# A change to a kernel

A Trainium2 kernel in Tile. Each change is traced through the code before it is run; then its result is given, and at the end why.

## The inputs

From the reference program:

~~~python
kernel_name = 'mk_adaln_ffn_d1_seqx_r2_fff9f0'
~~~

The reference program's inputs, by name, type and shape:

~~~text
x: float32 [4, 1024, 512]
cond_256: float32 [4, 128]
L0_cond_q_right: float32 [4, 128]
L0_cond_spectral_gate: float32 [1, 1, 1, 128]
L0_ffn_gate_w: float32 [8, 512]
L0_ffn_fc1_w: float32 [8, 2048, 512]
L0_ffn_fc1_b: float32 [8, 1, 2048]
L0_ffn_fc2_w: float32 [8, 2048, 512]
L0_ffn_fc2_b: float32 [8, 1, 512]
~~~

## The kernel

This version passes the check below. Parts that the changes do not touch are left out, as marked.

~~~python
from contextlib import ExitStack
import concourse.bass as bass
import concourse.tile as tile
from concourse import mybir
from concourse.ap import dram_disjoint_views
from concourse.masks import make_identity, make_upper_triangular
from concourse._compat import with_exitstack
F32 = mybir.dt.float32
BF16 = mybir.dt.bfloat16
F16 = mybir.dt.float16
I32 = mybir.dt.int32
AF = mybir.ActivationFunctionType
ALU = mybir.AluOpType
AX = mybir.AxisListType
PSUM = bass.MemoryType.PSUM
P = 128
D = 512
NJ = 4
E = 8
K = 2
H = 2048
N = 4096
NT = N // P
CAP = K * (N // E)
NS = E * CAP // P
HALF = 512
PER = HALF // P
NG = 4
HG = H // NG
HB = HG // 2
NHC = H // P
DB = D // 2
EPS = 1e-8
CW = 32
QT = P // CW
SIGN_L = ((1, -1, -1, -1), (1, 1, -1, 1), (1, 1, 1, -1), (1, -1, 1, 1))
SIGN_R = ((1, 1, 1, 1), (-1, 1, -1, 1), (-1, 1, 1, -1), (-1, -1, 1, 1))
@with_exitstack
def kernel_body(
    ctx: ExitStack,
    tc: tile.TileContext,
    x: bass.AP,
# ... lines 43 to 50 left out
):
    nc = tc.nc
    V = nc.vector
    const = ctx.enter_context(tc.tile_pool(name="const", bufs=1))
    wpool = ctx.enter_context(tc.tile_pool(name="wpool", bufs=2))
    wsum = ctx.enter_context(tc.tile_pool(name="wsum", bufs=1))
    dram = ctx.enter_context(tc.tile_pool(name="dram", bufs=1, space=bass.MemoryType.DRAM))
    choice = dram.tile([N, 4], F32, name="choice")
    q_sb = const.tile([P, 33 + NJ * E], F32, name="q_sb")
    gw_sb = q_sb[:, 33:].rearrange("p (i e) -> p i e", e=E)
    b1_sb = const.tile([P, E, NHC], F32, name="b1_sb")
    nc.sync.dma_start(q_sb, small)
    nc.scalar.dma_start(b1_sb, b1)
    ident = const.tile([P, P], F32, name="ident")
    picked = const.tile([P, NT, 4], F32, name="picked")
    M = const.tile([P, NJ, NJ], F32, name="M")
    slot_tok = const.tile([P, NS], I32, name="slot_tok")
    slot_add = const.tile([P, NS], I32, name="slot_add")
    slot_cho = const.tile([P, NS], I32, name="slot_cho")
    def load_w1(k):
        e, g = divmod(k, NG)
        w = wpool.tile([P, 2, 2, 2, HB], F32, tag="w1", name=f"w1_{k}")
        nc.sync.dma_start(w, w1[e, g])
        return w
    def load_w2(k):
        e, g = divmod(k, NG)
        w = wpool.tile([P, 2, 2, D], F32, tag="w2", name=f"w2_{k}")
        nc.sync.dma_start(
            w, w2[e, g * HG : (g + 1) * HG, :].rearrange("(a c p) d -> p a c d", p=P, c=2)
        )
        return w
    def sums(pool, tag, k, shape, b11, b12, b21, b22, minus=False):
        t = [pool.tile(shape, F32, tag=f"{tag}{i}", name=f"{tag}{i}_{k}") for i in range(4)]
        G = nc.gpsimd
        steps = [
            lambda: G.tensor_tensor(t[0], b12, b11, ALU.subtract),
            lambda: G.tensor_tensor(t[1], b22, t[0], ALU.subtract),
            lambda: G.tensor_tensor(t[2], *((b12, b22) if minus else (b22, b12)), ALU.subtract),
            lambda: G.tensor_tensor(t[3], b21, t[1], ALU.subtract),
        ]
        return [b11, b21, b22, t[3], t[0], t[1], t[2]], steps
    def left1(k, w):
        s = [wsum.tile([P, 2, HB], F32, tag=f"s{i}", name=f"s{i}_{k}") for i in range(4)]
        G = nc.gpsimd
        steps = [
            lambda: G.tensor_tensor(s[0], w[:, 1, 0], w[:, 1, 1], ALU.add),
            lambda: G.tensor_tensor(s[1], s[0], w[:, 0, 0], ALU.subtract),
            lambda: G.tensor_tensor(s[2], w[:, 0, 0], w[:, 1, 0], ALU.subtract),
            lambda: G.tensor_tensor(s[3], w[:, 0, 1], s[1], ALU.subtract),
        ]
        return [w[:, 0, 0], w[:, 0, 1], s[3], w[:, 1, 1], s[0], s[1], s[2]], steps
    HS = HALF // 2
    def left_sub(k, n, block):
        G = nc.gpsimd
        t = wsum.tile([P, 4, P], F32, tag=f"sub{n}", name=f"sub{n}_{k}")
        def b(m, c):
            return block[:, c, m * P : (m + 1) * P]
        steps = [
            lambda: G.tensor_tensor(t[:, 0], b(1, 0), b(1, 1), ALU.add),
            lambda: G.tensor_tensor(t[:, 1], t[:, 0], b(0, 0), ALU.subtract),
            lambda: G.tensor_tensor(t[:, 2], b(0, 0), b(1, 0), ALU.subtract),
            lambda: G.tensor_tensor(t[:, 3], b(0, 1), t[:, 1], ALU.subtract),
        ]
        return [b(0, 0), b(0, 1), t[:, 3], b(1, 1), t[:, 0], t[:, 1], t[:, 2]], steps
    def right_sub(pool, e, n, block):
        t = pool.tile([P, 4, HS], F32, tag=f"xsub{n}", name=f"xsub{n}_{e}")
        def b(c, h):
            return block[:, c, h * HS : (h + 1) * HS]
        steps = [
            lambda: V.tensor_tensor(t[:, 0], b(0, 1), b(0, 0), ALU.subtract),
            lambda: V.tensor_tensor(t[:, 1], b(1, 1), t[:, 0], ALU.subtract),
            lambda: V.tensor_tensor(t[:, 2], b(1, 1), b(0, 1), ALU.subtract),
            lambda: V.tensor_tensor(t[:, 3], b(1, 0), t[:, 1], ALU.subtract),
        ]
        return [b(0, 0), b(1, 0), b(1, 1), t[:, 3], t[:, 0], t[:, 1], t[:, 2]], steps
    def right2(k, w):
        return sums(
            wsum,
            "t",
            k,
            [P, 2, DB],
            w[:, 0, :, :DB],
            w[:, 0, :, DB:],
            w[:, 1, :, :DB],
            w[:, 1, :, DB:],
            minus=True,
        )
    KE = K * E
    TG = 16
    GROUPS = NT // TG
    TC = 8
    BIG = 1.5 * 2.0**23
    PT = CAP // P
    WIDE = 40.0
    with ExitStack() as rctx:
        rctx.enter_context(tc.manual_schedule())
        rp = rctx.enter_context(tc.tile_pool(name="rp", bufs=1))
        xp = rctx.enter_context(tc.tile_pool(name="xp", bufs=GROUPS * NJ))
        gp = rctx.enter_context(tc.tile_pool(name="gp", bufs=2))
        oh = rctx.enter_context(tc.tile_pool(name="oh", bufs=2))
        rps = rctx.enter_context(tc.tile_pool(name="rps", bufs=2, space=PSUM))
        tps = rctx.enter_context(tc.tile_pool(name="tps", bufs=1, space=PSUM))
        def bank(pool, tag, n=""):
            return pool.tile([P, 512], F32, tag=tag, name=f"{tag}{n}")
        xb = {}
        for g in range(GROUPS):
            for j in range(NJ):
                xb[g, j] = xp.tile([P, QT, TG * CW], F32, tag="xb", name=f"xb{g}_{j}")
                nc.sync.dma_start(xb[g, j], xt[g, j])
        w1_next, w2_next = load_w1(0), load_w2(0)
        sign = rp.tile([P, 2, NJ, NJ], F32, name="sign")
# ... lines 162 to 167 left out
        eps = rp.tile([P, 1], F32, name="eps")
        V.memset(eps, EPS)
        PK = 2
        Gw = rp.tile([P, PK, NJ, CW], F32, name="Gw")
        V.memset(Gw, 0.0)
        make_identity(nc, ident)
        upper = rp.tile([P, P], BF16, name="upper")
        make_upper_triangular(nc, upper, 1.0, diag=False)
        ones = rp.tile([P, P], BF16, name="ones")
        nc.gpsimd.memset(ones, 1.0)
        def iota(shape, pattern, base, mult, name):
            i = rp.tile(shape, I32, name=name + "_i")
            nc.gpsimd.iota(i, pattern=pattern, base=base, channel_multiplier=mult)
            return i
        MID = N // 2
        TILES = [P, E, PT]
# ... lines 184 to 195 left out
        SUM = 4
        PAD = TG - SUM
        cnt = [
            [rp.tile([P, PAD + TG + 1, KE], BF16, name=f"cnt{g}_{i}") for i in range(3)]
# ... lines 200 to 205 left out
        ss = rp.tile([P, 2], F32, name="ss")
        sq = rp.tile([P, 2, NJ], F32, name="sq")
        for s in range(2):
            nc.scalar.activation(sq[:, s], q4[:, s, 0, :], AF.Square, accum_out=ss[:, s : s + 1])
        rt = rp.tile([P, 2], F32, name="rt")
        nc.scalar.activation(rt, ss, AF.Sqrt, bias=eps)
        LR = rp.tile([P, 2, NJ, NJ], F32, name="LR")
        V.tensor_tensor(LR, q4, sign, ALU.mult)
        CUBE = [P, NJ, NJ, NJ]
        prod = rp.tile(CUBE, F32, name="prod")
# ... lines 216 to 222 left out
        GC = [P, NJ, E, NJ]
        gprod = rp.tile(GC, F32, name="gprod")
# ... lines 225 to 230 left out
        G = rp.tile([P, NJ, E], F32, name="G")
        V.tensor_reduce(G, gprod, AX.X, ALU.add)
        rr = rp.tile([P, 2], F32, name="rr")
        V.reciprocal(rr, rt)
        rt2 = rp.tile([P, 2], F32, name="rt2")
# ... lines 236 to 238 left out
        norm = rp.tile([P, 1], F32, name="norm")
# ... lines 240 to 243 left out
        rev = rp.tile([P, E], F32, name="rev")
        V.tensor_copy(rev, rev_i)
        mid = (P - 1) / 2
        lane = rp.tile([P, P, TC, K], F16, name="lane")
        tile_no = rp.tile([P, E, PT, TC, K], F16, name="tile_no")
        for k in range(K):
            lane_f = rp.tile([P, P], F32, name=f"lane_f{k}")
# ... lines 251 to 258 left out
            tile_f = rp.tile(TILES, F32, name=f"tile_f{k}")
# ... lines 260 to 266 left out
        tok_f = rp.tile([P, NT], F32, name="tok_f")
        V.tensor_copy(tok_f, tok_i)
        tok_no = rp.tile([P, NT, K], F16, name="tok_no")
        V.tensor_copy(tok_no, tok_f.unsqueeze(2).to_broadcast([P, NT, K]))
        place = rp.tile([P, PT], F32, name="place")
# ... lines 272 to 275 left out
        second = rp.tile([P, NT], F32, name="second")
        rank_first = rp.tile([P, NT, K], F32, name="rank_first")
        tok_ps = bank(tps, "tok_ps")[:, : K * NS].rearrange("p (k s) -> p k s", k=K)
        BK = TG // PK
# ... lines 280 to 293 left out
        def turned(g):
            t = gp.tile([P, BK, CW], F32, tag="lt", name=f"lts{g}")
            V.transpose(t.rearrange("p t w -> p (t w)"), lt_ps[g])
            lg[g] = t[:, :, : PK * E].rearrange("p b (s e) -> p s b e", s=PK)
        def choose(g):
            ts = slice(g * TG, (g + 1) * TG)
            mask = cnt[g][0][:, PAD : PAD + TG].rearrange("p t (k e) -> p t k e", k=K)
            def over_e(a):
                return a.unsqueeze(2).to_broadcast(T8)
            mx = gp.tile([P, TG], F32, tag="mx", name=f"mx{g}")
            V.tensor_reduce(mx.rearrange("p (s b) -> p s b", s=PK), lg[g], AX.X, ALU.max)
            d = gp.tile(T8, F32, tag="d", name=f"d{g}")
# ... lines 306 to 313 left out
            ex = gp.tile(T8, F32, tag="ex", name=f"ex{g}")
            nc.scalar.activation(ex, d, AF.Exp)
            q = gp.tile(T8, F32, tag="q", name=f"q{g}")
            V.scalar_tensor_tensor(q, d, 0.0, revb, ALU.is_equal, ALU.mult)
            for k in range(K):
# ... lines 319 to 321 left out
                if k == 0:
                    V.scalar_tensor_tensor(ex, mask[:, :, 0, :], -2.0, ex, ALU.mult, ALU.add)
                    V.tensor_reduce(second[:, ts], ex, AX.X, ALU.max)
                    q = gp.tile(T8, F32, tag="q", name=f"q1{g}")
# ... lines 326 to 352 left out
        def places(g):
            each = [P, TG, K]
            r = gp.tile([P, TG, KE], F32, tag="r", name=f"r{g}")
# ... lines 356 to 358 left out
            loc = gp.tile(each, F32, tag="loc", name=f"loc{g}")
            V.tensor_reduce(loc, r.rearrange("p t (k e) -> p t k e", k=K), AX.X, ALU.add)
            h = gp.tile(each, F32, tag="h", name=f"h{g}")
            V.tensor_scalar(h, loc, 1.0 / P, BIG, ALU.mult, ALU.add)
            V.tensor_scalar(h, h, BIG, None, ALU.subtract)
            lo = gp.tile(each, F16, tag="lo", name=f"lo{g}")
            hi = gp.tile(each, F16, tag="hi", name=f"hi{g}")
# ... lines 366 to 370 left out
        A, W = {}, {}
        def one_hots(g, c, hi, lo, parts=1, by_tile=True):
# ... lines 373 to 377 left out
            B = oh.tile(of_tile, F16, tag="B", name=f"B{g}_{c}")
            W[g, c] = oh.tile(of_tile, F16, tag="W", name=f"W{g}_{c}")
            A[g, c] = oh.tile([P, P, TC * K], F16, tag="A", name=f"A{g}_{c}")
            V.tensor_tensor(B, tile_no, hi.unsqueeze(1).to_broadcast(of_tile), ALU.is_equal)
            if by_tile:
                for t in range(TC):
# ... lines 384 to 387 left out
                    )
            else:
                V.tensor_tensor(W[g, c], B, tok.unsqueeze(1).to_broadcast(of_tile), ALU.mult)
            n = TC * K // parts
            for i in range(parts):
                part = slice(i * n, (i + 1) * n)
                V.tensor_tensor(
                    A[g, c][:, :, part],
                    lane[:, :, part],
                    lo[:, part].unsqueeze(1).to_broadcast([P, P, n]),
                    ALU.is_equal,
                )
        def tokens(g, c):
            for t in range(TC):
                for k in range(K):
                    nc.tensor.matmul(
                        tok_ps[:, k, :],
                        lhsT=A[g, c][:, :, t * K + k],
                        rhs=W[g, c][:, :, t * K + k],
                        start=g == 0 and c == 0 and t == 0 and k == 0,
                        stop=g == GROUPS - 1 and c == TG // TC - 1 and t == TC - 1,
                        skip_group_check=True,
                    )
        last = GROUPS - 1
# ... lines 412 to 426 left out
        total = rp.tile([P, KE], F32, name="total")
# ... lines 428 to 431 left out
        SE = [P, E, PT]
        placed = place.unsqueeze(1).to_broadcast(SE)
        left = [rp.tile(SE, F32, name=f"left{k}") for k in range(K)]
        has = rp.tile([P, K, E, PT], F32, name="has")
        any_ = rp.tile(SE, F32, name="any")
        has0 = has[:, 0]
        def of_e(k):
            return total[:, k * E : (k + 1) * E].unsqueeze(2).to_broadcast(SE)
        Q = nc.gpsimd
        Q.tensor_tensor(left[0], of_e(0), placed, ALU.subtract)
        Q.tensor_scalar(has0, left[0], 0.5, None, ALU.is_ge)
        Q.tensor_scalar(has[:, 1], has0, -1.0, 1.0, ALU.mult, ALU.add)
        Q.tensor_tensor(left[1], of_e(1), placed, ALU.add)
        Q.tensor_scalar(left[1], left[1], CAP - 0.5, None, ALU.is_ge)
        Q.tensor_tensor(any_, has0, left[1], ALU.add)
        Q.tensor_scalar(any_, any_, 0.5, -float(N), ALU.is_ge, ALU.mult)
        at = places(last)
        one_hots(last, 0, *at, parts=2)
        tokens(last, 0)
        one_hots(last, 1, *at, parts=2, by_tile=False)
        tokens(last, 1)
        any_ = any_.rearrange("p e s -> p (e s)")
        tok = rp.tile([P, K, NS], F32, name="tok")
        V.tensor_tensor(tok, tok_ps, has.rearrange("p k e s -> p k (e s)"), ALU.mult)
        tokf = rp.tile([P, NS], F32, name="tokf")
# ... lines 457 to 459 left out
        den = rp.tile([P, NT], F32, name="den")
        V.tensor_scalar(den, second, 1.0, None, ALU.add)
        V.reciprocal(picked[:, :, 0], den)
        V.tensor_tensor(picked[:, :, 1], second, picked[:, :, 0], ALU.mult)
        V.tensor_copy(picked[:, :, 2:], rank_first)
        t = rp.tile([P, NS], F32, name="t")
        V.tensor_scalar(t, tokf, -(P - 1) / 2, 1.0 / P, ALU.add, ALU.mult)
        V.tensor_scalar(t, t, BIG, None, ALU.add)
        V.tensor_scalar(t, t, BIG, None, ALU.subtract)
        u = rp.tile([P, NS], F32, name="u")
        V.scalar_tensor_tensor(u, t, -float(P), tokf, ALU.mult, ALU.add)
        V.scalar_tensor_tensor(u, u, float(NT), t, ALU.mult, ALU.add)
        V.tensor_copy(slot_cho, u)
    hp = ctx.enter_context(tc.tile_pool(name="hp", bufs=1))
    vp = ctx.enter_context(tc.tile_pool(name="vp", bufs=1))
    xdp = ctx.enter_context(tc.tile_pool(name="xdp", bufs=2))
    xtp = ctx.enter_context(tc.tile_pool(name="xtp", bufs=1))
    xgp = ctx.enter_context(tc.tile_pool(name="xgp", bufs=1))
    op = ctx.enter_context(tc.tile_pool(name="op", bufs=1))
    ap = ctx.enter_context(tc.tile_pool(name="ap", bufs=1))
    sp = ctx.enter_context(tc.tile_pool(name="sp", bufs=2))
    ps_x = ctx.enter_context(tc.tile_pool(name="ps_x", bufs=1, space=PSUM))
    ps_1 = ctx.enter_context(tc.tile_pool(name="ps_1", bufs=4, space=PSUM))
    ps_2 = ctx.enter_context(tc.tile_pool(name="ps_2", bufs=3, space=PSUM))
    SLOTS = CAP // P
    LEFT, RIGHT = slice(0, DB), slice(DB, D)
    STORED = (0, 1, 4, 5, 2, 3, 6, 7)
    NK = E * NG
    LAG = 2
    slots_of = [xgp.tile([P, PER, D], F32, name=f"rows{half}") for half in range(2)]
    def gather(e, st, src, at):
        t = slots_of[at // PER][:, at % PER]
        s = e * SLOTS + st
        nc.gpsimd.indirect_dma_start(
            out=t,
            out_offset=None,
            in_=src,
            in_offset=bass.IndirectOffsetOnAxis(ap=slot_tok[:, s : s + 1], axis=0),
        )
        return t
    def bank1(name):
        return ps_1.tile([P, HALF], F32, tag="p1", name=name)
    beside = [hp.tile([P, 4, 2, HALF], F32, name=f"beside{i}") for i in range(2)]
    unused = [hp.tile([P, 2, HALF], F32, name=f"hidden{i}") for i in range(3)]
    stored, turned_of = {}, {}
    out_of = dram_disjoint_views(out, SLOTS)
    class Rows:
        def __init__(self, e):
            self.e = e
            self.c = sp.tile([P, SLOTS, 4], F32, tag="c", name=f"c_{e}")
            self.w = sp.tile([P, SLOTS], F32, tag="w", name=f"w_{e}")
            self.rows = [None] * SLOTS
        def gather_choice(self, st):
            s = self.e * SLOTS + st
            nc.gpsimd.indirect_dma_start(
                out=self.c[:, st, :],
                out_offset=None,
                in_=choice,
                in_offset=bass.IndirectOffsetOnAxis(ap=slot_cho[:, s : s + 1], axis=0),
            )
        def gather_rows(self, st):
            assert self.e == E - 1 or STORED.index(st) in turned_of[self.e + 1]
            self.rows[st] = gather(self.e, st, out, STORED.index(st))
        def weights(self):
            mine = sp.tile([P, SLOTS, K], F32, tag="mine", name=f"mine_{self.e}")
            V.tensor_scalar(mine, self.c[:, :, K:], float(E - self.e), None, ALU.is_equal)
            V.tensor_tensor(mine, mine, self.c[:, :, :K], ALU.mult)
            V.tensor_reduce(self.w, mine, AX.X, ALU.add)
        def weigh(self, st, acc, columns=slice(0, D)):
            r = self.rows[st][:, columns]
            V.scalar_tensor_tensor(r, acc, self.w[:, st : st + 1], r, ALU.mult, ALU.add)
        def scatter(self, st):
            s = self.e * SLOTS + st
            stored.setdefault(self.e, set()).add(st)
            nc.gpsimd.indirect_dma_start(
                out=out_of[st],
                out_offset=bass.IndirectOffsetOnAxis(ap=slot_add[:, s : s + 1], axis=0),
                in_=self.rows[st],
                in_offset=None,
                bounds_check=N - 1,
                oob_is_err=False,
            )
        def store(self, st, acc):
            if self.e == E - 1:
                self.weigh(st, acc)
                self.scatter(st)
                return
            nc.scalar.activation(acc, acc, AF.Copy, scale=self.w[:, st : st + 1])
            r = self.rows[st]
            nc.gpsimd.tensor_tensor(r, acc, r, ALU.add)
            self.scatter(st)
    class Slots:
        def __init__(self, e):
            self.e = e
            self.a = xdp.tile([P, NJ, HALF], F32, tag="xa", name=f"xa_{e}")
            self.c = xtp.tile([P, 2, HALF], F32, tag="xc", name=f"xc_{e}")
            self.b = xdp.tile([P, 2, HALF], F32, tag="xb", name=f"xb_{e}")
            self.rotated = 0
        def gather(self, half):
            for st in range(half * PER, (half + 1) * PER):
                gather(self.e, st, x, st)
        def gather_ahead(self, t, half, st):
            s = self.e * SLOTS + half * PER + st
            nc.gpsimd.indirect_dma_start(
                out=t,
                out_offset=None,
                in_=xq,
                in_offset=bass.IndirectOffsetOnAxis(ap=slot_tok[:, s : s + 1], axis=0),
            )
        def exchange(self, t, half, at, b):
            assert self.e == 1 or all(
                STORED[half * PER + st] in stored[self.e - 2] for st in range(at, at + t.shape[1])
            )
            for q in range(QT):
                nc.sync.dma_start(
                    slots_of[half][
                        q * CW : (q + 1) * CW, at : at + t.shape[1], b * P : (b + 1) * P
                    ],
                    t[b * CW : (b + 1) * CW, :, q * P : (q + 1) * P],
                )
        def arrive(self, half, part):
            n = PER if half == 0 else 2
            t = self.a if half == 0 else self.b
            at = part // 2 * n
            if part % 2 == 0:
                return [
                    lambda st=st: self.gather_ahead(t[:, st], half, at + st) for st in range(n)
                ]
            return [lambda b=b: self.exchange(t, half, at, b) for b in range(QT)]
        def turn_squares(self, half, j, t):
            V.transpose(
                t.rearrange("p (a w) -> p a w", w=CW),
                slots_of[half].rearrange("p s (q j w) -> p j (s q) w", q=QT, j=NJ)[:, j],
            )
            if j == NJ - 1:
                for st in range(PER):
                    turned_of.setdefault(self.e, set()).add(half * PER + st)
        def steps(self, half):
            bank = {}
            def squares(j):
                bank[j] = self.bank(half, j, ps_x, "xps")
                self.turn_squares(half, j, bank[j])
# ... lines 602 to 609 left out
        def of(self, half, i):
            return self.a[:, i] if half == 0 else (self.c[:, i] if i < 2 else self.b[:, i - 2])
        def bank(self, half, j, pool, tag):
            return pool.tile([P, HALF], F32, tag=tag, name=f"xps_{self.e}_{half}_{j}")
        def transpose(self, half, j, st, t):
            nc.tensor.transpose(
                t[:, st * P : (st + 1) * P], slots_of[half][:, st, j * P : (j + 1) * P], ident
            )
        def add(self, half, i, j, t):
            self.rotated += i == NJ - 1
            self.weighted(self.of(half, i), i, j, t)
        def weighted(self, to, i, j, t):
            if j == 0:
                nc.scalar.activation(to, t, AF.Copy, scale=M[:, i, 0:1])
            else:
                V.scalar_tensor_tensor(to, t, M[:, i, j : j + 1], to, ALU.mult, ALU.add)
        def factors(self):
            return sums(
                xtp,
                "x",
                self.e,
                [P, 2, HALF],
                self.a[:, :2],
                self.c,
                self.a[:, 2:],
                self.b,
            )
# ... lines 637 to 639 left out
    def turn(n=1):
        for _ in range(n):
            if background:
                background.pop(0)()
        if fetches:
            fetches.pop(0)()
    def product2(out, st0, factors, n, first, tiles=range(2)):
        for m in tiles:
            for c in range(2):
                nc.tensor.matmul(
                    out[m] if isinstance(out, list) else out[:, m],
                    lhsT=factors[0][n][:, c, (st0 + m) * P : (st0 + m + 1) * P],
                    rhs=factors[1][n][:, c, :],
                    start=first and c == 0 and (m == 0 or isinstance(out, list)),
                    stop=c == 1,
                    skip_group_check=True,
                )
        if st0 + 2 == PER and 1 in tiles and n in (2, 4, 5):
            unused.append(factors[0][n])
            if n == 2 and waiting:
                background.insert(0, waiting.pop())
    waiting = []
    def chain(k):
        h11, h22, h21, r12 = (beside[k % 2][:, i] for i in range(4))
        s1, s2 = unused.pop(0), unused.pop(0)
        hidden[k] = [h11, h21, None, h22, s1, s2, r12]
        def last():
            hidden[k][2] = s4 = unused.pop(0)
            V.tensor_tensor(s4, h21, s2, ALU.subtract)
        background[:0] = [
            lambda: V.scalar_tensor_tensor(s1, r12, 0.0, h22, ALU.max, ALU.add),
            lambda: V.tensor_tensor(s2, s1, h11, ALU.subtract),
            lambda: V.scalar_tensor_tensor(r12, r12, 0.0, h11, ALU.max, ALU.subtract),
        ]
        (waiting if k else background).append(last)
    hidden = {}
    def relu(h):
        nc.scalar.activation(h, h, AF.Relu)
    def within(out, subs, n, i, first=False):
        nc.tensor.matmul(
            out,
            lhsT=subs[0][n][i],
            rhs=subs[1][n][i],
            start=first,
            stop=True,
            skip_group_check=True,
        )
    def layer1(k, factors, subs):
        e, g = divmod(k, NG)
        lo, hi = (b1_sb[:, e, g * 4 + 2 * a : g * 4 + 2 * a + 2] for a in range(2))
        h = beside[k % 2]
        h11, h22, h21, r12 = (h[:, i] for i in range(4))
        A, B = slice(0, HS), slice(HS, HALF)
        a = [bank1(f"a{m}_{k}") for m in range(2)]
        def half(out, m, n, first):
            for c in range(2):
                nc.tensor.matmul(
                    out,
                    lhsT=factors[0][n][:, c, m * P : (m + 1) * P],
                    rhs=factors[1][n][:, c, :],
                    start=first and c == 0,
                    stop=c == 1,
                    skip_group_check=True,
                )
        for m in range(2):
            half(a[m], m, 0, True)
            nc.scalar.activation(h11[:, m], a[m], AF.Identity, bias=lo[:, m : m + 1])
            yield
        for m in range(2):
            half(a[m], m, 5, False)
            nc.scalar.activation(r12[:, m], a[m], AF.Identity, bias=lo[:, m : m + 1])
            if m == 1:
                nc.scalar.activation(h21[:, m], a[m], AF.Identity, bias=hi[:, m : m + 1])
            yield
        def singles(bank, n, first=False):
            within(bank[:, A], subs, n, 1, first)
            within(bank[:, B], subs, n, 2)
        def both(bank, n, o, i, first=False):
            within(bank[:, A], subs, n, i, first)
            within(bank[:, B], subs, o, i)
        def add(two, m, half, bank):
            to = two[:, :, m, half]
            V.tensor_tensor(to, bank.rearrange("p (n s) -> p n s", n=2), to, ALU.add)
        def add_twice(two, bank):
            to = two[:, :, :, B]
            term = bank.rearrange("p (n s) -> p n s", n=2).unsqueeze(2).to_broadcast([P, 2, 2, HS])
            V.tensor_tensor(to, term, to, ALU.add)
        def add_to_both(two, m, half, term):
            to = two[:, :, m, half]
            V.tensor_tensor(to, term.unsqueeze(1).to_broadcast([P, 2, HS]), to, ALU.add)
        def add_pair(one, bank):
            V.tensor_tensor(one[:, 0], bank, one[:, 0], ALU.add)
        two = h[:, 0:3:2]
        t, u = bank1(f"t1_{k}"), bank1(f"u1_{k}")
        singles(a[0], 6)
        nc.scalar.activation(h21[:, 0], a[0], AF.Identity, bias=hi[:, 0:1])
        both(t, 1, 6, 0, True)
        add(two, 0, A, t)
        yield
        both(t, 1, 6, 5)
        add(two, 0, B, t)
        both(u, 1, 6, 4, True)
        add_twice(two, u)
        yield
        both(t, 1, 6, 6)
        add(two, 1, B, t)
        singles(u, 1, True)
        add_pair(h11, u)
        yield
        both(t, 1, 6, 3)
        add(two, 1, A, t)
        relu(h11)
        yield
        nc.scalar.activation(h22[:, 1], h21[:, 1], AF.Copy)
        two = h[:, 1:4:2]
        b, t4 = bank1(f"b_{k}"), bank1(f"t4_{k}")
        singles(b, 4, True)
        V.tensor_tensor(h22[:, 0], b, h21[:, 0], ALU.add)
        within(t4[:, A], subs, 4, 0, True)
        add_to_both(two, 0, A, t4[:, A])
        yield
        within(t4[:, A], subs, 4, 5)
        within(t4[:, B], subs, 4, 4)
        add_to_both(two, 0, B, t4[:, A])
        to = two[:, :, :, B]
        term = t4[:, B].unsqueeze(1).unsqueeze(1).to_broadcast([P, 2, 2, HS])
        V.tensor_tensor(to, term, to, ALU.add)
        yield
        three = h[:, 2:4]
        t, u = bank1(f"t3_{k}"), bank1(f"u3_{k}")
        singles(b, 2)
        within(t4[:, A], subs, 4, 6)
        add_to_both(two, 1, B, t4[:, A])
        both(t, 3, 2, 0, True)
        add_pair(r12, b)
        add(three, 0, A, t)
        yield
        within(t4[:, A], subs, 4, 3)
        add_to_both(two, 1, A, t4[:, A])
        relu(h22)
        both(t, 3, 2, 5)
        add(three, 0, B, t)
        both(u, 3, 2, 4, True)
        add_twice(three, u)
        yield
        both(t, 3, 2, 6)
        add(three, 1, B, t)
        singles(u, 3, True)
        add_pair(h21, u)
        yield
        both(t, 3, 2, 3)
        add(three, 1, A, t)
        relu(h21)
        chain(k)
        yield
    PAIRS = (slice(0, 2 * P), slice(2 * P, 4 * P))
    def layer1_plain(k, w, x):
        e, g = divmod(k, NG)
        lo, hi = (b1_sb[:, e, g * 4 + 2 * a : g * 4 + 2 * a + 2] for a in range(2))
        h11, h22, h21, r12 = (beside[k % 2][:, i] for i in range(4))
        for half in range(2):
            to = ((h11, lo, AF.Relu), (h21, hi, AF.Relu)) if half == 0 else (
                (h22, hi, AF.Relu), (r12, lo, AF.Identity))
            blocks = (0, 1) if half == 0 else (1, 0)
            ps = [[bank1(f"p{half}{n}{m}_{k}") for m in range(2)] for n in range(2)]
            read = None
            parts = PAIRS if half == 0 else (slice(0, HALF),)
            for at, i in ((at, i) for at in parts for i in range(NJ)):
                done = i == NJ - 1 and at.stop == HALF
                for n, block in enumerate(blocks):
                    for m in range(2):
                        nc.tensor.matmul(
                            ps[n][m][:, at],
                            lhsT=w[:, block, i // 2, i % 2, m * P : (m + 1) * P],
                            rhs=x.of(half, i)[:, at],
                            start=i == 0 and at.start == 0,
                            stop=i == NJ - 1,
                            skip_group_check=True,
                        )
                        if read:
                            read()
                            read = None
                        if done:
                            h, bias, func = to[n]
                            read = lambda h=h[:, m], ps=ps[n][m], func=func, b=bias[:, m : m + 1]: (
                                nc.scalar.activation(h, ps, func, bias=b)
                            )
                if done:
                    read()
                if half == 1 and done:
                    chain(k)
                if len(parts) == 1 or i % 2:
                    yield
    def first_layers():
        xs = Slots(0)
# ... lines 835 to 837 left out
        def banks(half):
            return [xs.bank(half, j, *((ps_x, "xps") if j == 3 else (ps_2, "p2"))) for j in range(NJ)]
        def rotated(half):
            t = banks(half)
            for st in range(PER):
                for j in range(NJ):
                    xs.transpose(half, j, st, t[j])
            for i in range(NJ):
                for j in range(NJ):
                    xs.add(half, i, j, t[j])
# ... lines 848 to 864 left out
        rotated_by_pairs()
        xf, fill = xs.factors()
        left_f, w1_t = None, None
        w1_of = {}
        lefts, right_subs = {}, {}
        TURN_OF_SUM = {8: 2, 11: 0, 12: 1, 13: 3}
        nxt = None
        ARRIVE = (
            {
# ... lines 874 to 889 left out
        for k in range(NK):
            e, g = divmod(k, NG)
            if k + 1 < NK:
                w1_t = load_w1(k + 1)
                if k == 0:
                    loaded[1] = load_w2(1)
                w1_of[k + 1] = w1_t
                left_n, steps = left1(k + 1, w1_t)
            else:
                left_n, steps = None, []
            if g == 0 and e + 1 < E:
                nxt = Slots(e + 1)
# ... lines 902 to 904 left out
            if k == 0:
                rights[0], more = right2(0, w2_next)
                lefts[1], first_sub = left_sub(1, 1, w1_t[:, 0, 1])
                lefts[6], second_sub = left_sub(1, 6, left_n[6])
                for f in [*more, *steps, *first_sub, *second_sub]:
                    f()
            ahead = {i: [] for i in range(14)}
            def later(steps, turns):
                for f, i in zip(steps, turns):
                    ahead[i].append(f)
            if k:
                for n, block, turns in (
                    (4, left_f[4], (2, 2, 3, 3)),
                    (2, left_f[2], (4, 4, 5, 5)),
                    (3, w1_of[k][:, 1, 1], (6, 6, 7, 7)),
                ):
                    lefts[n], more = left_sub(k, n, block)
                    later(more, turns)
                if k == 1 or g == 0:
                    for n, turns in (
                        (6, (2, 2, 3, 3)),
                        (4, (3, 4, 4, 5)),
                        (2, (2, 4, 7, 10)),
                        (3, (3, 5, 8, 10)),
                    ):
                        right_subs[n], more = right_sub(xtp, e, n, xf[n])
                        later(more, turns)
                if k == 1:
                    right_subs[1], more = right_sub(xtp, e, 1, xf[1])
                    later(more, (0, 0, 1, 1))
                units = layer1(k, (left_f, xf), (dict(lefts), right_subs))
            else:
                units = layer1_plain(k, w1_next, xs)
            for i, _ in enumerate(units):
                now[:] = k, i
                if k > 1 and i == 3:
                    loaded[k] = load_w2(k)
                if k:
                    if i == 8 and k + 1 < NK:
                        for n, block, turns in (
                            (1, w1_of[k + 1][:, 0, 1], (8, 8, 9, 9)),
                            (6, left_n[6], (9, 10, 10, 11)),
                        ):
                            lefts[n], more = left_sub(k + 1, n, block)
                            later(more, turns)
                        if g == NG - 1:
                            right_subs[1], more = right_sub(xtp, e + 1, 1, xf_n[1])
                            later(more, (10, 12, 12, 13))
                    for f in ahead[i]:
                        f()
                if k == 0 and i == 2:
                    rotated(1)
                    for f in fill:
                        f()
                if k == 0 and i == 1:
                    nc.scalar.dma_start(choice.rearrange("(p t) c -> p t c", p=P), picked)
                    nc.scalar.dma_start(*(a.rearrange("(b r) d -> r b d", r=PT) for a in (out, x)))
                if e + 1 < E:
                    for part in ARRIVE[e > 0].get((g, i), ()):
                        fetches.extend(nxt.arrive(*part))
                    if (g, i) in (((1, 7), (2, 6)) if e else ((1, 11), (2, 6))):
                        background.extend(nxt.steps(g - 1))
                if k and left_n and i in TURN_OF_SUM:
                    steps[TURN_OF_SUM[i]]()
                if k and fill_n and i >= 10:
                    assert nxt.rotated == 2 * NJ
                    fill_n.pop(0)()
                yield
            left_f = left_n
            if g == NG - 1 and e + 1 < E:
                xf = xf_n
    loaded = {}
    rights = {}
    biases = {}
    def load_b2(e):
        b2_sb = op.tile([P, D], F32, tag="b2", name=f"b2_{e}")
        nc.gpsimd.dma_start(b2_sb, b2[e : e + 1, :].to_broadcast([P, D]))
        biases[e] = b2_sb.unsqueeze(1).to_broadcast([P, 4, D])
    def second_layers():
        accs, rows = {}, {}
        def banks(name, separate):
            if separate:
                return [bank1(f"{name}_{m}")[:, :DB] for m in range(2)]
            return ps_2.tile([P, 2, DB], F32, tag="p2", name=name)
        def add(to, a, b):
            if isinstance(a, list):
                for m in range(2):
                    V.tensor_tensor(to[:, m], a[m], b[:, m], ALU.add)
            else:
                V.tensor_tensor(to, a, b, ALU.add)
        def start(k, st0):
            e, g = divmod(k, NG)
            before = biases[e] if g == 0 else accs[st0]
            a = banks(f"a2_{k}_{st0}", (k, st0) == units[-1])
            v1 = vp.tile([P, 2, DB], F32, tag="v", name=f"v1_{k}_{st0}")
            product2(a, st0, (hidden[k], rights[k]), 0, True)
            add(v1, a, before[:, :2, :DB])
            return a, v1
        units = [(k, st0) for k in range(NK) for st0 in range(0, PER, 2)]
        a, v1 = start(0, 0)
        yield
        for n, (k, st0) in enumerate(units):
            e, g = divmod(k, NG)
            if g == 0:
                before = biases[e]
                acc = accs[st0] = ap.tile([P, 4, D], F32, tag=f"acc{st0}", name=f"acc{st0}_{e}")
            else:
                before = acc = accs[st0]
            factors = (hidden[k], rights[k])
            if g == 2 and st0 == 0:
                r = rows[e] = Rows(e)
                fetches.extend(lambda st=st, r=r: r.gather_choice(st) for st in range(SLOTS))
            if g == (NG - 1 if e + 1 < E else 2) and st0 == 0:
                fetches.extend(lambda st=st, r=rows[e]: r.gather_rows(st) for st in STORED)
            if g == NG - 1 and st0 == 0:
                background.append(rows[e].weights)
                if e + 1 < E:
                    fetches.append(lambda e=e: load_b2(e + 1))
            top, low = slice(0, 2), slice(2, 4)
            o11, o12 = acc[:, top, :DB], acc[:, top, DB:]
            o21, o22 = acc[:, low, :DB], acc[:, low, DB:]
            i12, i21, i22 = before[:, top, DB:], before[:, low, :DB], before[:, low, DB:]
            b = ps_2.tile([P, 2, DB], F32, tag="p2", name=f"b2_{k}_{st0}")
            product2(b, st0, factors, 1, True)
            V.tensor_tensor(o11, b, v1, ALU.add)
            yield
            product2(a, st0, factors, 5, False)
            add(o12, a, i12)
            yield
            tiles = STORED[2 * st0 : 2 * st0 + 4]
            last = n + 1 == len(units)
            if last:
                while background or fetches:
                    turn()
                r = rows[e]
                for m in range(2):
                    r.weigh(tiles[m], o11[:, m], LEFT)
                    r.weigh(tiles[m], o12[:, m], RIGHT)
                    r.weigh(tiles[2 + m], i21[:, m], LEFT)
                b = banks("b_last", True)
                product2(b, st0, factors, 4, True)
                add(o22, b, i22)
                product2(a, st0, factors, 6, False)
                add(o22, a, o22)
                for m in range(2):
                    product2(b, st0, factors, 2, False, (m,))
                    r.weigh(tiles[m], b[m], RIGHT)
                    r.scatter(tiles[m])
                for m in range(2):
                    r.weigh(tiles[2 + m], o22[:, m], RIGHT)
                for m in range(2):
                    product2(a, st0, factors, 3, False, (m,))
                    r.weigh(tiles[2 + m], a[m], LEFT)
                    r.scatter(tiles[2 + m])
                return
            product2(b, st0, factors, 4, True)
            yield
            product2(a, st0, factors, 6, False)
            V.tensor_tensor(o22, a, i22, ALU.add)
            V.tensor_tensor(o22, b, o22, ALU.add)
            yield
            last_of_group = st0 + 2 == PER
            if last_of_group and k + 1 < NK:
                rights[k + 1], more = right2(k + 1, loaded[k + 1])
            ahead = start(*units[n + 1])
            yield
            product2(a, st0, factors, 3, False)
            V.tensor_tensor(o21, a, i21, ALU.add)
            if last_of_group and k + 1 < NK:
                for f in more[:3]:
                    f()
            yield
            product2(b, st0, factors, 2, False)
            V.tensor_tensor(o12, b, o12, ALU.add)
            if last_of_group and k + 1 < NK:
                more[3]()
            if g == NG - 1:
                for i, st in enumerate(tiles):
                    background.append(
                        lambda st=st, r=rows[e], a=acc[:, i, :]: r.store(st, a)
                    )
            yield
            a, v1 = ahead
    PACE = (
        [(1, 1)] * 2 + [(1, 1)] * 4 + [(0, 0)] + [(0, 1)] * 5 + [(1, 1), (0, 0)],
# ... lines 1090 to 1093 left out
    with tc.manual_schedule():
        first, second = first_layers(), second_layers()
        for _ in range(2 * NJ + LAG):
            next(first)
            turn()
        going = True
        while going:
            going = False
            for n, gen in enumerate((first, second)):
                if next(gen, "end") != "end":
                    going = True
                k, i = now
                turn(1 if k in (0, NK - 1) else PACE[3 if k == 1 else min(k % NG, 2)][i][n])
        while background:
            turn()
def kernel(**inputs):
# ... lines 1110 to 1136 left out
    for name, v in laid.items():
        v = np.ascontiguousarray(v)
        arrays[f"in_{name}_dram"] = v
        args.append(
            nc.dram_tensor(
# ... lines 1142 to 1144 left out
    args.append(nc.dram_tensor("out_0_dram", (N, D), F32, kind="ExternalOutput").ap())
# ... lines 1146 to 1150 left out
~~~

## The check

Each version is built for the chip and then run in the instruction-level simulator with its race detector on. The run must end, and the outputs must be finite and agree with the reference within bounds. A version can fail by a data race, a semaphore race, a deadlock, NaN or inf, wrong values, a read of memory that it has not written, or a refusal by the build. The simulator fills memory that was never written with NaN and refuses most reads of bytes that still belong to an earlier tile. Tile gives a tile its slot at its first write; tiles of one tag take their slots in the order in which the code first writes them, while other ready work may be reordered; a deadlock over slots is found when the kernel is built.

## Change 1, to the kernel above

~~~diff
--- before.py
+++ after.py
@@ -100,9 +100,9 @@
         ]
         return [w[:, 0, 0], w[:, 0, 1], s[3], w[:, 1, 1], s[0], s[1], s[2]], steps
     HS = HALF // 2
-    def left_sub(k, n, block):
+    def left_sub(k, n, block, tag=None):
         G = nc.gpsimd
-        t = wsum.tile([P, 4, P], F32, tag=f"sub{n}", name=f"sub{n}_{k}")
+        t = wsum.tile([P, 4, P], F32, tag=f"sub{tag or n}", name=f"sub{n}_{k}")
         def b(m, c):
             return block[:, c, m * P : (m + 1) * P]
         steps = [
@@ -471,7 +471,6 @@
         V.scalar_tensor_tensor(u, u, float(NT), t, ALU.mult, ALU.add)
         V.tensor_copy(slot_cho, u)
     hp = ctx.enter_context(tc.tile_pool(name="hp", bufs=1))
-    vp = ctx.enter_context(tc.tile_pool(name="vp", bufs=1))
     xdp = ctx.enter_context(tc.tile_pool(name="xdp", bufs=2))
     xtp = ctx.enter_context(tc.tile_pool(name="xtp", bufs=1))
     xgp = ctx.enter_context(tc.tile_pool(name="xgp", bufs=1))
@@ -704,11 +703,8 @@
         for m in range(2):
             half(a[m], m, 0, True)
             nc.scalar.activation(h11[:, m], a[m], AF.Identity, bias=lo[:, m : m + 1])
-            yield
-        for m in range(2):
-            half(a[m], m, 5, False)
-            nc.scalar.activation(r12[:, m], a[m], AF.Identity, bias=lo[:, m : m + 1])
             if m == 1:
+                nc.scalar.activation(r12[:, m], a[m], AF.Identity, bias=lo[:, m : m + 1])
                 nc.scalar.activation(h21[:, m], a[m], AF.Identity, bias=hi[:, m : m + 1])
             yield
         def singles(bank, n, first=False):
@@ -727,20 +723,39 @@
         def add_to_both(two, m, half, term):
             to = two[:, :, m, half]
             V.tensor_tensor(to, term.unsqueeze(1).to_broadcast([P, 2, HS]), to, ALU.add)
+        def add_twice_to_both(two, term):
+            to = two[:, :, :, B]
+            term = term.unsqueeze(1).unsqueeze(1).to_broadcast([P, 2, 2, HS])
+            V.tensor_tensor(to, term, to, ALU.add)
         def add_pair(one, bank):
             V.tensor_tensor(one[:, 0], bank, one[:, 0], ALU.add)
-        two = h[:, 0:3:2]
-        t, u = bank1(f"t1_{k}"), bank1(f"u1_{k}")
+        two, three = h[:, 0:3:2], h[:, 2:4]
+        t5 = bank1(f"t5_{k}")
+        singles(a[0], 5)
+        nc.scalar.activation(r12[:, 0], a[0], AF.Identity, bias=lo[:, 0:1])
+        within(t5[:, A], subs, 5, 0, True)
+        yield
         singles(a[0], 6)
         nc.scalar.activation(h21[:, 0], a[0], AF.Identity, bias=hi[:, 0:1])
+        within(t5[:, B], subs, 5, 4)
+        add_to_both(three, 0, A, t5[:, A])
+        yield
+        t, u = bank1(f"t1_{k}"), bank1(f"u1_{k}")
+        within(t5[:, A], subs, 5, 5)
+        add_to_both(three, 0, B, t5[:, A])
+        add_twice_to_both(three, t5[:, B])
         both(t, 1, 6, 0, True)
         add(two, 0, A, t)
         yield
+        within(t5[:, A], subs, 5, 6)
+        add_to_both(three, 1, B, t5[:, A])
         both(t, 1, 6, 5)
         add(two, 0, B, t)
         both(u, 1, 6, 4, True)
         add_twice(two, u)
         yield
+        within(t5[:, A], subs, 5, 3)
+        add_to_both(three, 1, A, t5[:, A])
         both(t, 1, 6, 6)
         add(two, 1, B, t)
         singles(u, 1, True)
@@ -761,11 +776,8 @@
         within(t4[:, A], subs, 4, 5)
         within(t4[:, B], subs, 4, 4)
         add_to_both(two, 0, B, t4[:, A])
-        to = two[:, :, :, B]
-        term = t4[:, B].unsqueeze(1).unsqueeze(1).to_broadcast([P, 2, 2, HS])
-        V.tensor_tensor(to, term, to, ALU.add)
-        yield
-        three = h[:, 2:4]
+        add_twice_to_both(two, t4[:, B])
+        yield
         t, u = bank1(f"t3_{k}"), bank1(f"u3_{k}")
         singles(b, 2)
         within(t4[:, A], subs, 4, 6)
@@ -913,26 +925,29 @@
                 for f, i in zip(steps, turns):
                     ahead[i].append(f)
             if k:
+                lefts[5], more = left_sub(k, 5, left_f[5], 4)
+                later(more, (0, 0, 1, 1))
                 for n, block, turns in (
-                    (4, left_f[4], (2, 2, 3, 3)),
-                    (2, left_f[2], (4, 4, 5, 5)),
-                    (3, w1_of[k][:, 1, 1], (6, 6, 7, 7)),
+                    (2, left_f[2], (2, 3, 4, 4)),
+                    (3, w1_of[k][:, 1, 1], (4, 5, 5, 6)),
                 ):
                     lefts[n], more = left_sub(k, n, block)
                     later(more, turns)
                 if k == 1 or g == 0:
                     for n, turns in (
-                        (6, (2, 2, 3, 3)),
-                        (4, (3, 4, 4, 5)),
-                        (2, (2, 4, 7, 10)),
-                        (3, (3, 5, 8, 10)),
+                        (5, (1, 2, 3, 4)),
+                        (6, (2, 3, 4, 5)),
+                        (4, (5, 6, 7, 9)),
+                        (2, (6, 7, 10, 11)),
+                        (3, (7, 10, 11, 12)),
                     ):
                         right_subs[n], more = right_sub(xtp, e, n, xf[n])
                         later(more, turns)
                 if k == 1:
                     right_subs[1], more = right_sub(xtp, e, 1, xf[1])
                     later(more, (0, 0, 1, 1))
-                units = layer1(k, (left_f, xf), (dict(lefts), right_subs))
+                its = dict(lefts)
+                units = layer1(k, (left_f, xf), (its, right_subs))
             else:
                 units = layer1_plain(k, w1_next, xs)
             for i, _ in enumerate(units):
@@ -950,6 +965,9 @@
                         if g == NG - 1:
                             right_subs[1], more = right_sub(xtp, e + 1, 1, xf_n[1])
                             later(more, (10, 12, 12, 13))
+                    if i == 6:
+                        its[4], more = left_sub(k, 4, left_f[4])
+                        later(more, (6, 6, 7, 7))
                     for f in ahead[i]:
                         f()
                 if k == 0 and i == 2:
@@ -994,9 +1012,13 @@
                 V.tensor_tensor(to, a, b, ALU.add)
         def start(k, st0):
             e, g = divmod(k, NG)
-            before = biases[e] if g == 0 else accs[st0]
+            if g == 0:
+                before = biases[e]
+                accs[st0] = ap.tile([P, 4, D], F32, tag=f"acc{st0}", name=f"acc{st0}_{e}")
+            else:
+                before = accs[st0]
             a = banks(f"a2_{k}_{st0}", (k, st0) == units[-1])
-            v1 = vp.tile([P, 2, DB], F32, tag="v", name=f"v1_{k}_{st0}")
+            v1 = accs[st0][:, :2, :DB]
             product2(a, st0, (hidden[k], rights[k]), 0, True)
             add(v1, a, before[:, :2, :DB])
             return a, v1
@@ -1005,11 +1027,8 @@
         yield
         for n, (k, st0) in enumerate(units):
             e, g = divmod(k, NG)
-            if g == 0:
-                before = biases[e]
-                acc = accs[st0] = ap.tile([P, 4, D], F32, tag=f"acc{st0}", name=f"acc{st0}_{e}")
-            else:
-                before = acc = accs[st0]
+            acc = accs[st0]
+            before = biases[e] if g == 0 else acc
             factors = (hidden[k], rights[k])
             if g == 2 and st0 == 0:
                 r = rows[e] = Rows(e)
~~~

### Trace

1. The diff, hunk by hunk.
 - `left_sub` gains `tag`, so the slot tag `sub{tag or n}` can differ from the name.
 - Pool `vp` (tag `v`) goes.
 - `layer1`: whole product 5 (`half(a[m], m, 5, False)`) is replaced by a 2x2 sub-block product through a new `p1` bank `t5` and through `a[0]`. The writes of `r12` and `h21` move.
 - The `add_twice_to_both` helper is added, and `three` is bound earlier.
 - Driver: `lefts[5]` goes on tag `sub4`, `its[4]` is made at `i == 6`, `right_subs[5]` uses new tag `xsub5`, and several turns move.
 - `second_layers`: `v1` becomes `accs[st0][:, :2, :DB]`, and the `acc` tile is created in `start`.

2. Unit count. Before: 0,1 for product 0, 2,3 for product 5, then 4 to 13. Now: 0,1; 2 is `singles(a[0], 5)`; 3 is `singles(a[0], 6)`; 4 is `both(t, 1, 6, 0, True)`; 5; 6; 7 ends with `relu(h11)`; 8 is `singles(b, 4, True)`; 9 to 13 follow. That is again 14, so `ahead` and `PACE` indices keep their meaning. Turn `i` runs after unit `i`.

3. Algebra of product 5. Formerly it entered `a[0]`, `a[1]`, hence both row tiles of `r12` and `h21`. Now `r12[:,1]` and `h21[:,1]` start as product 0 plus bias, while `r12[:,0]` and `h21[:,0]` also take sub-products 1 and 2. `t5[:,A]` runs 0, +5, +6, +3 and is added to `three` (`h21`, `r12`) at (0,A), (0,B), (1,B), (1,A); `t5[:,B]` holds 4 and goes to B of both tiles. Product 4 has this same schedule through `t4`. `h22[:,1]` copies `h21[:,1]` in unit 8, after product 5's last addition in unit 6. The values agree, apart from fp32 rounding.

4. PSUM bits. `within(t5[:, A], subs, 5, 0, True)` clears the whole bank's bits. Then `within(t5[:, B], subs, 5, 4)` has no start and finds clear bits, so it overwrites; the Trainium skill's PSUM page states this overwrite, and also that the clear covers the whole 2 KiB bank. No later start hits `t5`. `a[0]` gets no second start either, so it accumulates.

5. Are four `p1` slots enough? The order of first writes is a0, a1, t5, t, u. `u` (unit 5) can take the slot of a1 (last read in unit 1) or a0 (unit 3). `b` and `t4` in unit 8 follow t5 (ends in 6), t (7) and u (6). Every release precedes the claim in issue order.

6. Are the sub-sums ready? Left 5 has turns (0,0,1,1), complete before unit 2. Right 5 has t0 at 1 (read in unit 3), t1 at 2 (unit 4), t2 at 3 (unit 5), t3 at 4 (unit 6). Right 6: t0 at 2 and t1 at 3 for unit 5, t2 at 4 for unit 6, t3 at 5 for unit 7. Right 4: t0 at 5, t1 at 6 for unit 9, t2 at 7 for 10, t3 at 9 for 11. Right 2: 6, 7, 10, 11 against units 11, 11, 12, 13. Right 3: 7, 10, 11, 12 against 11, 11, 12, 13. Left 2 ends at 4 and left 3 at 6; first use is unit 10. None is late.

7. Shared tag `sub4`. `sub5_k` is last read in unit 6 (`within(t5[:, A], subs, 5, 3)`). `its[4]` is made after unit 6 with turns (6,6,7,7), appended before `for f in ahead[i]`, and unit 8 reads `subs[0][4]`; `subs[0]` is the very dict `its`. `sub4_k` is last read in unit 10 (`4, 6`; index 3 in unit 11 is a plain block). `sub5_{k+1}` is written at turn 0 of the next trip. The slot alternates cleanly.

8. Sources of those sums. `left_f[5]` is `s[1]`, rewritten at turn 12 and directly read last in unit 6. `left_f[4]` is `s[0]`, rewritten at turn 11 after unit 11. `xf[5]` is tag `x1`, refilled at turn 11 when `g == NG - 1`; its last direct read is in unit 2. For k = 1 everything was filled in k = 0.

9. Does the earlier write of `r12[:,1]`, `h21[:,1]` overwrite what layer 2 still needs? With `2 * NJ + LAG` = 10 steps ahead, unit 1 of k = 2 is first-step 23, and second has issued steps 0 to 12. For k = 0, `st0` = 2: product 1 (`h21`) is step 8, product 6 (`r12`) step 11. Both were issued, and Tile orders the write after the reads. Later trips shift both sides by 14.

10. `v1` in the accumulator. `add(v1, a, before[:, :2, :DB])` is in place with identical patterns for g > 0, then `o11 = b + v1` in place. For g = 0 it fills a new tile from the bias; `o12`, `o21`, `o22` are each written from `biases[e]` before any read. The final unit's list form indexes `to[:, m]`, which still fits.

11. Does the new `acc0` claim its slot before the old stores are issued? Claim: `start(k+1, 0)`, step 12 of the g = 3 trip; stores: queued at step 7. Step 7 pairs with first-layer turn i = 9 of a g = 0 trip, and step 12 with i = 0 of the next. The printed `PACE[0]` gives, after the append, 1 at i = 9, 1 at 10, 1 at 11, 2 at 12: five turns for four stores. Older items (three from `chain`, one from `waiting`, `weights`) drain at i = 0 to 5. The next `chain` comes at i = 13. The stores are issued first.

12. Same for `acc2`: stores appended at i = 2 of the g = 1 trip, claim at i = 7, formerly i = 10. The `waiting` item goes in front, so five turns are needed, plus remains of `chain`. The pace for that trip is left out, so this is not fixed by printed lines; one turn per call would finish at i = 4.

13. Space, with growth of 4096 (`xsub5`) minus 2048 (`v`). Bytes per partition after the change: const 2628, wpool 32768, wsum 26624, hp 45056, xdp 24576, xtp 16384 + 4096 + 24576 = 45056, xgp 16384, op 2048, ap 16384, sp 448. The sum is 211972. The Trainium skill's SBUF page gives about 208 KiB usable, 212992. About 1 KiB is left, padding of `q_sb` included.

14. Operands: each added VectorE add takes one PSUM and one SBUF input, both fp32 from partition 0; GpSimd touches only SBUF. Each `within` output is 256 columns inside one bank.

15. Weighing: no certain fault appears. The riskiest new access is the early claim of the `acc` slots in `start`; the printed `PACE[0]` closes it for `acc0`, while `acc2` rests on an omitted pace with room of about three trips. The tight space total comes next. The forecast is a pass.

Verdict before the run: it passes the check (chance of passing: 84 in 100).

### Result

The version passed the check.

## Why change 1 passed

A near version read memory that it had not written, or went out of bounds:

~~~text
RuntimeError: Attempt to read data for sbuf tensor sub5_1_801 (id: 143) accessed memory that's uninitialized
~~~

From that version to this one:

~~~diff
--- before.py
+++ after.py
@@ -927,8 +927,8 @@
             if k:
                 lefts[5], more = left_sub(k, 5, left_f[5], 4)
-                later(more, (0, 1, 2, 3))
+                later(more, (0, 0, 1, 1))
                 for n, block, turns in (
-                    (2, left_f[2], (4, 4, 5, 5)),
-                    (3, w1_of[k][:, 1, 1], (6, 6, 7, 7)),
+                    (2, left_f[2], (2, 3, 4, 4)),
+                    (3, w1_of[k][:, 1, 1], (4, 5, 5, 6)),
                 ):
                     lefts[n], more = left_sub(k, n, block)
@@ -968,5 +968,5 @@
                     if i == 6:
                         its[4], more = left_sub(k, 4, left_f[4])
-                        later(more, (7, 7, 8, 9))
+                        later(more, (6, 6, 7, 7))
                     for f in ahead[i]:
                         f()
~~~

The easiest place to break is the order of block sums against the unit that reads them. `left_sub` returns `[b(0, 0), b(0, 1), t[:, 3], b(1, 1), t[:, 0], t[:, 1], t[:, 2]]`, so index 2 is the sum made last. `singles` reads index 1 and index 2, and `singles(a[0], 5)` is unit 2. Callables in `ahead[i]` run only after unit i, so `t[:, 3]` must have a turn of 1 or less. `later(more, (0, 0, 1, 1))` gives it turn 1.

The near version had `(0, 1, 2, 3)`: unit 2 read `t[:, 3]` before turn 3 wrote it. The message names `sub5_1`, the tile of k = 1. In k = 0 only `sub1` and `sub6` tiles are made, so nothing before k = 1 had written the slot of tag `sub4`, and by unit 2 turns 0 and 1 had filled only `t[:, 0]` and `t[:, 1]`.

Product 4 has the same pattern: `singles(b, 4, True)` in unit 8 reads index 2. With `(7, 7, 8, 9)` that sum came at turn 9; `(6, 6, 7, 7)` puts it at turn 7. That second late sum is read from the code; no message shows it (not run alone). The deciding rule, that the turn of a sum read in its own trip must be below its reading unit, comes from the code; the refusal of unwritten bytes is the checker's, shown by the message.

On a chip. No chip run of this version is shown, and a pass in the simulator leaves that open.

The trace in hindsight. The forecast was right. Step 6 decided it: "Left 5 has turns (0,0,1,1), complete before unit 2", with step 7 doing the same for `its[4]` before unit 8.

Step 7 is false where it says "`sub5_k` is last read in unit 6". Index 3 of the left list is the plain block `b(1, 1)`; the tile's last read is `t[:, 2]`, through `within(t5[:, A], subs, 5, 6)` in unit 5. The slot handover still holds.

Step 12 rested on the left-out part of `PACE`, and its deadlock doubt is settled by the pass. So is the space total of step 13: 211972 bytes recounts correctly and the build accepted it.

Step 15 misstates the room for `acc2` as "about three trips". By step 12's own count, at one turn per call the stores finish at i = 4 and the claim is at i = 7 of the same trip, which is three units.

To carry over. When a product is split into sub-block products whose factor sums are computed in scheduled turns, map each list index to the step that writes it, and check that its turn comes before the first unit that reads that index; here index 2 is the last sum written and the first one read.
